# A change to a kernel

A Trainium2 kernel in raw Bass. Each change is traced through the code before it is run; then its result is given, and at the end why.

## The inputs

From the reference program:

~~~python
kernel_name = 'mk_adj_resnorm_d1_adj_r2_b3974e'
_drawn_inputs = setup_inputs
def setup_inputs(seed: int=0):
    np.random.seed(seed)
    _w = jnp.asarray
    def _rec_inputs():
        import jax
        import jax.numpy as jnp
        _gk = jax.random.key(seed)
        x = -0.0002928 + 1 * jax.random.normal(jax.random.fold_in(_gk, 1), (2048, 512), jnp.float32)
        _w = (1.0 + jnp.arange(2048, dtype=jnp.float32)) ** (-0.5)
        _w = _w / _w.mean()
        _pij = jnp.clip(0.00195312 * _w[:, None] * _w[None, :], 0.0, 1.0)
        _a = jax.random.uniform(jax.random.fold_in(_gk, 2), (2048, 2048)) < _pij
        _af = _a.astype(jnp.float32)
        adj = _af
        return (x, adj)
    x, adj = _rec_inputs()
    def _L0_gnn_setup():
        import jax, jax.numpy as jnp
        import numpy as np
        N = 2048
        D_IN = 512
        H = 16
        DH = D_IN // H
        ALPHA = 0.2
        MASK_VAL = -65500.0
        key = jax.random.key(seed)
        ks = jax.random.split(key, 7)
        x = jax.random.normal(ks[0], (N, D_IN), dtype=jnp.float32)
        adj = jax.random.randint(ks[1], (N, N), 0, 2).astype(jnp.float32)
        s = 1.0 / np.sqrt(D_IN)
        W_seq = jax.random.normal(ks[2], (D_IN, D_IN), dtype=jnp.float32) * s
        a1 = jax.random.normal(ks[3], (DH,), dtype=jnp.float32) / np.sqrt(DH)
        a2 = jax.random.normal(ks[4], (DH,), dtype=jnp.float32) / np.sqrt(DH)
        W_out = jax.random.normal(ks[5], (D_IN, D_IN), dtype=jnp.float32) * s
        b_out = jax.random.normal(ks[6], (D_IN,), dtype=jnp.float32) * 0.01
        return {'x': x, 'adj': adj, 'W_seq': W_seq, 'a1': a1, 'a2': a2, 'W_out': W_out, 'b_out': b_out}
    _L0_gnn_all = _L0_gnn_setup()
    _L0_gnn_in = {k: v for k, v in _L0_gnn_all.items() if k in ('W_seq', 'a1', 'a2', 'W_out', 'b_out')}
    del _L0_gnn_all
    return {'x': x, 'adj': adj, 'L0_gnn_W_seq': _L0_gnn_in['W_seq'], 'L0_gnn_a1': _L0_gnn_in['a1'], 'L0_gnn_a2': _L0_gnn_in['a2'], 'L0_gnn_W_out': _L0_gnn_in['W_out'], 'L0_gnn_b_out': _L0_gnn_in['b_out']}
def setup_inputs(seed=0):
    import zlib
    import numpy as np
    out = dict(_drawn_inputs(seed))
    spreads = {}
    factors = {'L0_gnn_b_out': 7.183}
    for name, (base, spread) in spreads.items():
        noise = np.random.default_rng([zlib.crc32(name.encode()), seed]).standard_normal(out[name].shape)
        drawn = base * np.exp(spread * noise) if base else spread * noise
        out[name] = jnp.asarray(drawn.astype(out[name].dtype))
    for name, factor in factors.items():
        out[name] = (out[name] * factor).astype(out[name].dtype)
    return out
~~~

## The kernel

This version passes the check below. Parts that the changes do not touch are left out, as marked.

~~~python
from contextlib import ExitStack
import concourse.bass as bass
from concourse import mybir
F32 = mybir.dt.float32
F16 = mybir.dt.float16
U32 = mybir.dt.uint32
I8 = mybir.dt.int8
F8 = mybir.dt.float8e4
ALU = mybir.AluOpType
ACT = mybir.ActivationFunctionType
AX = mybir.AxisListType
P = 128
N, D, H, DH = 2048, 512, 16, 32
NT = N // P
KT = D // P
SLOPE = 0.2
EPS = 1e-5
HW = DH + 1
VW = 2 * HW
LO = (2.0 ** 11, 1.0)
TOP = 2.0 ** 13
TINY = 2.0 ** -100
EDGE = 56.0
BASE = 64.0
RING = NT
GRP = 4
GROUPS = H // GRP
ITB = 3
BANKS = -(-NT // ITB)
BW = ITB * HW
FULL = NT // ITB * ITB
XS, STAGE = 6, 4
FIVE, SIX, SEVEN = (1, 4, 7, 10, 13), (1, 4, 6, 9, 11, 14), (1, 3, 6, 8, 10, 12, 14)
DVE_TILES = (SIX, SIX, SEVEN, SEVEN, SIX, SIX, SIX, FIVE, SIX, SIX, SIX, FIVE, SIX, SEVEN, SEVEN, SEVEN)
MID, MID_AT = (0,) + (2,) * (H - 1), 7
ROUNDS = (4, 4, 4, 4, 4, 4, 4, 4, 4, 4, 4, 4, 5, 5, 6, 0)
SPLITS = ((1, 2, 3), (4,), (5,), (6,), (7,), (8,), (9,), (10,), (11,), (12,), (13,), (14,), (15,), (), (), ())
SUMS_AT = (None, 1) + (4,) * (H - 2)
VALUES_AT = ((0, 5, 10),) + ((1,),) * (H - 1)
HIGH_AT = ((3, 8, 13),) + ((6,),) * (H - 1)
LOW_AT = ((5, 10, 14),) + ((9,),) * (H - 1)
ADJ_SUMS_AT = 6
FINISH_AT = (11, 12, 13)
LAST = 6
def round_range(h):
    first = sum(ROUNDS[:h])
    return range(first, first + ROUNDS[h])
def dve_count(h, jt):
    return sum(len(DVE_TILES[k]) for k in range(h)) + sum(j in DVE_TILES[h] for j in range(jt + 1))
def act_count(h, jt):
    return NT * h + jt + 1 - dve_count(h, jt)
def gat_kernel(nc, x, adj, W_seq, a1, a2, W_out, b_out, out):
    with ExitStack() as ctx:
        def sb(name, shape, dt):
            return ctx.enter_context(nc.sbuf_tensor(name, shape, dt))
        def sem(name):
            return ctx.enter_context(nc.semaphore(name))
        adj8 = sb("adj8", [P, NT, N], I8)
        Vp = sb("Vp", [P, H, NT, 2, VW], F16)
        acc = sb("acc", [P, NT, H * HW], F32)
        abc = sb("abc", [P, 2, N], F32)
        tring = sb("tring", [P, RING, N], I8)
        low = sb("low", [P, 2, NT * HW], F32)
        cab = sb("cab", [P, GRP, 2, NT * HW], F32)
        ab = sb("ab", [P, NT, 2 * H], F32)
        Es = sb("Es", [P, NT, 2, H], F32)
        xp = sb("xp", [P, NT, 2, HW], F32)
        vsc = sb("vsc", [P, H], F32)
        seq = acc[:].rearrange("p t (h c) -> p t h c", c=HW)
        rows = abc[:].rearrange("p r n -> p (r n)")
        xs = rows[:, 0:XS * D].rearrange("p (r n) -> p r n", r=XS)
        xT = rows[:, XS * D:(XS + 2) * D].rearrange("p (r n) -> p r n", r=2)
        aT = abc[0:H, 1, :]
        half = D // 2
        WC = half + H
        flat = Vp[:].rearrange("p h t s c -> p (h t s c)")
        HV = NT * 2 * VW
        stage = flat[:, 0:2 * STAGE * N].bitcast(F32).rearrange("p (r n) -> p r n", r=STAGE)
        Wx = flat[:, 12 * HV:].bitcast(F32)[:, 0:2 * KT * WC].rearrange("p (k s c) -> p k s c", k=KT, s=2)
# ... lines 80 to 82 left out
        ones, mx, diag, mcol = misc[:, 0:P], misc[:, 128:160], misc[:, 160:192], misc[:, 192:193]
        Mb, vinv = misc[:, 196:196 + 2 * H], misc[:, 228:228 + H]
        idf = misc[:, 372:372 + P]
        E = tring[:, NT - 1, :].bitcast(F32).rearrange("p (t s h) -> p t s h", t=NT, s=2)
# ... lines 87 to 90 left out
        a12 = adj8[:, 0, 0:8 * DH].bitcast(F32)
# ... lines 92 to 94 left out
        def pair(k):
            return free[:, 2 * k * D:2 * (k + 1) * D].rearrange("p (r n) -> p r n", r=2)
        xr, hT, zt, et, yt, ot = (pair(k) for k in range(6))
        HID = 4
# ... lines 99 to 106 left out
        sums = ctx.enter_context(nc.psum_tensor("sums", [P, BANKS, 512], F32))
        bank = [sums[:, k, :] for k in range(BANKS)]
        bank += [ctx.enter_context(nc.psum_tensor(f"bank{k}", [P, 512], F32))[:] for k in range(BANKS, 8)]
        turned_a = (bank[0], bank[1], bank[2], bank[4])
        scratch = nc.dram_tensor("a_rows", [H, N], F32, kind="Internal")
        w_loaded, a12_loaded = [sem(f"w_loaded{k}") for k in range(KT)], sem("a12_loaded")
# ... lines 113 to 116 left out
        x_turned, x_copied, seq_made, ab_copied, seq_copied = (
            sem(s) for s in ("x_turned", "x_copied", "seq_made", "ab_copied", "seq_copied"))
        adj_cast, noedge_set, adj_fixed, adj_turned = (sem(s) for s in ("adj_cast", "noedge_set", "adj_fixed", "adj_turned"))
        adj_ready = [sem("adj_ready0"), sem("adj_ready1")]
        a_turned, a_copied = sem("a_turned"), sem("a_copied")
        a_stored = [sem(f"a_stored{c}") for c in range(4)]
        ones_set, mx_part, mx_ready, mx_turned, mcol_ready, diag_ready, mx_spread, Mb_ready = (
            sem(s) for s in ("ones_set", "mx_part", "mx_ready", "mx_turned", "mcol_ready", "diag_ready", "mx_spread", "Mb_ready"))
        e_in, e_out, r_sum, r_in, r_out = (sem(s) for s in ("e_in", "e_out", "r_sum", "r_in", "r_out"))
        vsc_step, e_scaled = sem("vsc_step"), sem("e_scaled")
        xp_made, high_made, v_ready = sem("xp_made"), sem("high_made"), sem("v_ready")
        abc_loaded = [sem("abc_loaded0"), sem("abc_loaded1")]
        above, u_ready, t_ready, t_free = sem("above"), sem("u_ready"), sem("t_ready"), sem("t_free")
# ... lines 130 to 142 left out
        def x_t(t):
            return x_n[t // 2, t % 2]
        def slot(jt):
            return tring[:, jt, :]
        def slot_free(eng, h, jt):
            if h > 0:
                eng.wait_ge(t_free, NT * (h - 1) + jt + 1)
            else:
                eng.wait_ge(adj_turned, NT)
        def row(h):
            return abc[:, h % 2, :]
        def row_loaded(eng, h):
            eng.wait_ge(abc_loaded[h % 2], 16 * (h // 2 + 1) + (48 if h % 2 == 0 else 0))
        @block.sync
        def _(sp):
            def load_x(t):
                if t >= XS:
                    sp.wait_ge(x_turned, t - XS + 1)
                sp.dma_start(xs[:, t % XS, :], x_t(t)).then_inc(x_loaded[t % XS], 16)
            def load_adj(t):
                if t >= STAGE:
                    sp.wait_ge(adj_cast, t - STAGE + 1)
                sp.dma_start(stage[:, t % STAGE, :], adj_n[t // 2, t % 2]).then_inc(adj_loaded[t % STAGE], 16)
            load_x(0)
            for k in range(KT):
                sp.dma_start(Wx[:, k, :, 0:half], W_seq[k * P:(k + 1) * P, :].rearrange("p (s c) -> p s c", s=2)).then_inc(w_loaded[k], 16)
                if k == 0:
                    sp.dma_start(a12[:, 0:DH], a1.rearrange("(o d) -> o d", o=1).partition_broadcast(P)).then_inc(a12_loaded, 16)
                    sp.dma_start(a12[:, DH:2 * DH], a2.rearrange("(o d) -> o d", o=1).partition_broadcast(P)).then_inc(a12_loaded, 16)
            for t in range(1, XS - 2):
                load_x(t)
            for t in range(NT):
                load_adj(t)
                if t + XS - 2 < NT:
                    load_x(t + XS - 2)
            for c in range(4):
                sp.wait_ge(a_copied, c + 1)
                sp.dma_start(scratch[:, c * 512:(c + 1) * 512], aT[:, c * 512:(c + 1) * 512]).then_inc(a_stored[c], 16)
            sp.wait_ge(x_turned, NT)
            for c in range(4):
                sp.wait_ge(a_stored[c], 16)
                sp.dma_start(row(0)[:, c * 512:(c + 1) * 512],
                             scratch[0:1, c * 512:(c + 1) * 512].partition_broadcast(P)).then_inc(abc_loaded[0], 16)
            for h in range(1, H):
                if h == 1:
                    sp.wait_ge(seq_made, NT)
                if h >= 2:
                    sp.wait_ge(t_ready, NT * (h - 1))
                sp.dma_start(row(h), scratch[h:h + 1, :].partition_broadcast(P)).then_inc(abc_loaded[h % 2], 16)
            sp.wait_ge(t_ready, NT * (H - 1))
            sp.dma_start(Wo_sb, W_out.rearrange("(k p) n -> p k n", p=P)).then_inc(wo_loaded, 16)
            sp.wait_ge(t_free, NT * (H - 2))
            sp.dma_start(bout, b_out.rearrange("(o d) -> o d", o=1).partition_broadcast(P)).then_inc(bout_loaded, 16)
            for i in range(NT + 2):
                r = i % 2
                if i < NT:
                    if i >= 2:
                        sp.wait_ge(y_ready, i - 1)
                    sp.dma_start(xr[:, r, :], x_t(i)).then_inc(xr_loaded[r], 16)
                if i >= 2:
                    sp.wait_ge(out_ready, i - 1)
                    sp.dma_start(out_n[(i - 2) // 2, i % 2], ot[:, r, :]).then_inc(stored[r], 16)
            for q in range(2):
                sp.wait_ge(stored[q], 16 * NT // 2)
        @block.tensor
        def _(pe):
            pe.wait_ge(ident, 2)
            def turn_x(t):
                r = t % 2
                pe.wait_ge(x_loaded[t % XS], 16 * (t // XS + 1))
                if t >= 2:
                    pe.wait_ge(x_copied, t - 1)
                for k in range(KT):
                    mm = pe.transpose(bank[r][:, k * P:(k + 1) * P], xs[:, t % XS, k * P:(k + 1) * P], idf)
                mm.then_inc(x_turned, 1)
            def project(t):
                r = t % 2
                pe.wait_ge(x_copied, t + 1)
                if t >= 2:
                    pe.wait_ge(seq_copied, t - 1)
                for k in range(KT):
                    if t == 0:
                        pe.wait_ge(wa_ready, 2 * k + 2)
                    for s in range(2):
                        mm = pe.matmul(bank[2 + 2 * s + r][:, 0:WC], xT[:, r, k * P:(k + 1) * P], Wx[:, k, s, :],
                                       start=(k == 0), stop=(k == KT - 1))
                mm.then_inc(seq_made, 1)
            def turn_adj(it):
                r = it % 2
                pe.wait_ge(adj_fixed, it + 1)
                if it >= 2:
                    pe.wait_ge(adj_ready[r], it // 2)
                for q in range(NT // 2):
                    mm = pe.transpose(bank[6 + r].bitcast(F16)[:, q * P:(q + 1) * P],
                                      tring[:, it, 2 * q * P:2 * (q + 1) * P].bitcast(F16), idh)
                mm.then_inc(adj_turned, 1)
            def turn_a(tiles):
                for t in tiles:
                    mm = pe.transpose(turned_a[t // 4][0:H, t % 4 * P:(t % 4 + 1) * P], ab[:, t, 0:H], idf)
                    if t % 4 == 3:
                        mm.then_inc(a_turned, 1)
            turn_x(0)
            for t in range(NT - 1):
                turn_x(t + 1)
                project(t)
                turn_adj(t)
            pe.wait_ge(x_copied, NT)
            pe.wait_ge(ab_copied, NT // 2)
            turn_a(range(0, NT // 2))
            project(NT - 1)
            pe.wait_ge(seq_copied, NT - 1)
            turn_a(range(NT // 2, NT - 1))
            turn_adj(NT - 1)
            pe.wait_ge(ab_copied, NT)
            turn_a(range(NT - 1, NT))
            pe.wait_ge(mx_ready, 1)
            pe.wait_ge(a_copied, 1)
            pe.transpose(bank[0][0:2 * H, 0:P], mx, idf).then_inc(mx_turned, 1)
            pe.wait_ge(ones_set, 1)
            pe.wait_ge(diag_ready, 1)
            pe.wait_ge(a_copied, 2)
            pe.matmul(bank[1][:, 0:2 * H], ones[0:2 * H, :], diag[0:2 * H, :], start=True, stop=True).then_inc(mx_spread, 1)
            pe.wait_ge(a_copied, 4)
            pe.wait_ge(seq_copied, NT)
            pe.wait_ge(Mb_ready, 1)
            for s in range(2):
                pe.wait_ge(adj_ready[s], NT // 2)
            def mask_products(h, jt, tiles):
                for it in tiles:
                    b, c = it // ITB, it % ITB
                    mm = pe.matmul(bank[b][:, 0:4 * BW].rearrange("p (v c w) -> p v c w", v=4, c=ITB)[:, :, c, :],
                                   slot(jt)[:, it * P:(it + 1) * P].bitcast(F8), Vp[:, h, jt, :, :],
                                   start=(jt == 0 and c == 0), stop=(jt == NT - 1), skip_group_check=True)
                return mm
            def adj_products(s):
                it, g = s % NT, s // NT
                pe.wait_ge(v_ready, GRP * (g + 1) + 1)
                if s >= 2:
                    pe.wait_ge(adj_copied, s - 1)
                for jt in range(NT):
                    for part in range(2):
                        mm = pe.matmul(bank[6 + s % 2][:, 0:GRP * HW], adj8[:, jt, it * P:(it + 1) * P].bitcast(F8),
                                       Vp[:, GRP * g:GRP * (g + 1), jt, part, HW:VW],
                                       start=(jt == 0 and part == 0), stop=(jt == NT - 1 and part == 1))
                mm.then_inc(adj_done, 1)
            for h in range(H):
                pe.wait_ge(v_ready, h + 2 if h > 0 else 1)
# ... lines 290 to 313 left out
            for i in range(NT + 1):
                if i < NT:
# ... lines 316 to 318 left out
                    for k in range(KT):
                        mm = pe.transpose(bank[6 + i % 2][:, k * P:(k + 1) * P], hid[:, i % HID, k * P:(k + 1) * P], idl)
                    mm.then_inc(h_turned, 1)
                if i >= 1:
                    q = (i - 1) % 2
# ... lines 324 to 328 left out
                    for k in range(KT):
                        mm = pe.matmul(bank[q], hT[:, q, k * P:(k + 1) * P], Wo_sb[:, k, :],
                                       start=(k == 0), stop=(k == KT - 1))
                    mm.then_inc(z_made, 1)
        @block.scalar
        def _(act):
            def copy_x(t):
                r = t % 2
                act.wait_ge(x_turned, t + 1)
                if t >= 2:
                    act.wait_ge(seq_made, t - 1)
                act.copy(xT[:, r, :], bank[r]).then_inc(x_copied, 1)
            def cast_adj(it):
                r = it % 2
                act.wait_ge(adj_loaded[it % STAGE], 16 * (it // STAGE + 1))
                if it >= 2:
                    act.wait_ge(noedge_set, it - 1)
                act.activation(tring[:, it, :], stage[:, it % STAGE, :], ACT.Copy, bias=BASE, scale=EDGE,
                               accum_out=deg[:, r:r + 1]).then_inc(adj_cast, 1)
            def copy_adj(it):
                act.wait_ge(adj_turned, it + 1)
                turned = bank[7].bitcast(I8).rearrange("p (q i s) -> p q s i", q=NT // 2, s=2)
                act.activation(adj8[:].rearrange("p (q s) n -> p q s n", s=2)[:, :, :, it * P:(it + 1) * P],
                               turned, ACT.Copy, bias=-BASE).then_inc(adj_ready[1], 1)
            copy_x(0)
            for t in range(NT):
                if t + 1 < NT:
                    copy_x(t + 1)
                cast_adj(t)
                if t % 2 == 0 and t > 0:
                    copy_adj(t - 1)
            def copy_a(c):
                act.wait_ge(a_turned, c + 1)
                act.copy(aT[:, c * 512:(c + 1) * 512], turned_a[c][0:H, :]).then_inc(a_copied, 1)
            for c in range(4):
                copy_a(c)
            copy_adj(NT - 1)
            act.wait_ge(e_in, 1)
            act.activation(E[:, :, 1, :], E[:, :, 0, :], ACT.Exp, scale=-SLOPE).then_inc(e_out, 1)
            act.wait_ge(e_out, 1)
            act.activation(E[:, :, 0, :], E[:, :, 0, :], ACT.Exp, scale=-1.0).then_inc(e_out, 1)
            def split_high(k, tiles=slice(0, NT)):
                act.wait_ge(xp_made, k + 2 if k > 0 else tiles.stop // (NT // 2))
                for s in range(2):
                    high = act.activation(Vp[:, k, tiles, 0, s * HW:(s + 1) * HW], xp[:, tiles, s, :], ACT.Copy, scale=1.0 / LO[s])
                high.then_inc(high_made, 1)
            def copy_adj_sums(s):
                it, g = s % NT, s // NT
                act.wait_ge(adj_done, s + 1)
                act.activation(acc[:, it, GRP * HW * g:GRP * HW * (g + 1)], bank[6 + s % 2][:, 0:GRP * HW],
                               ACT.Copy).then_inc(adj_copied, 1)
            def copy_low(tiles):
                if tiles.stop <= FULL:
                    made = sums[:, tiles.start // ITB:tiles.stop // ITB, 2 * BW:4 * BW].rearrange("p b (s w) -> p s b w", s=2)
                    into = low[:, :, HW * tiles.start:HW * tiles.stop].rearrange("p s (b w) -> p s b w", w=BW)
                else:
                    made = bank[BANKS - 1][:, 2 * BW:4 * BW].rearrange("p (s w) -> p s w", s=2)[:, :, 0:HW]
                    into = low[:, :, HW * FULL:HW * NT]
                return act.activation(into, made, ACT.Copy)
            for h in range(H):
                row_loaded(act, h)
                among, behind = ([], []) if h == 0 else (list(round_range(h - 1)[:MID[h - 1]]), list(round_range(h - 1)[MID[h - 1]:]))
                for jt in range(NT):
                    if jt not in DVE_TILES[h]:
                        slot_free(act, h, jt)
                        if h == 0 and jt == NT - 1:
                            act.wait_ge(e_scaled, 2)
                        act.activation(slot(jt), row(h), ACT.Sign, bias=ab[:, jt, H + h:H + h + 1],
                                       scale=-1.0).then_inc(u_ready, 1)
                    if h == 0 and jt == 0:
                        split_high(0, slice(0, NT // 2))
# ... lines 400 to 431 left out
        def _(dve):
# ... lines 433 to 442 left out
            def fix_adj(it):
                r, rows = it % 2, tring[:, it, :].bitcast(U32)
                dve.wait_ge(adj_cast, it + 1)
                dve.tensor_scalar(noedge[:, 4 * r:4 * r + 4], deg[:, r:r + 1].to_broadcast([P, 4]), N * BASE, EDGE,
                                  ALU.is_equal, ALU.mult).then_inc(noedge_set, 1)
                dve.wait_ge(noedge_set, it + 1)
                dve.tensor_tensor(rows, rows, noedge[:, 4 * r:4 * r + 4].bitcast(U32).to_broadcast([P, N // 4]),
                                  ALU.bitwise_or).then_inc(adj_fixed, 1)
            def copy_ab(t):
                r = t % 2
                dve.wait_ge(seq_made, t + 1)
                dve.tensor_copy(ab[:, t, 0:H], bank[2 + r][:, half:WC])
                dve.tensor_scalar(ab[:, t, H:2 * H], bank[4 + r][:, half:WC], -1.0, None, ALU.mult).then_inc(ab_copied, 1)
                for s in range(2):
                    dve.tensor_reduce(nbs[:, t, s * H // 2:(s + 1) * H // 2],
                                      bank[2 + 2 * s + r][:, 0:half].rearrange("p (h d) -> p h d", d=DH), AX.X, ALU.max,
                                      apply_absolute_value=True).then_inc(mx_part, 1)
            def copy_seq(t):
                for s in range(2):
                    copied = dve.tensor_copy(seq[:, t, s * H // 2:(s + 1) * H // 2, 0:DH],
                                             bank[2 + 2 * s + t % 2][:, 0:half].rearrange("p (h d) -> p h d", d=DH))
                copied.then_inc(seq_copied, 1)
            def largest(c):
                dve.wait_ge(ab_copied, 4 * c + 4)
                dve.wait_ge(mx_part, 8 * c + 8 + 2 * c)
                dve.tensor_reduce(mxc[:, c, 0:H], ab[:, 4 * c:4 * c + 4, H:2 * H].rearrange("p t h -> p h t"), AX.X, ALU.min,
                                  negate=True).then_inc(mx_part, 1)
                dve.tensor_reduce(mxc[:, c, H:2 * H], nbs[:, 4 * c:4 * c + 4].rearrange("p t h -> p h t"), AX.X,
                                  ALU.max).then_inc(mx_part, 1)
            def copy_adj(it):
                dve.wait_ge(adj_turned, it + 1)
                turned = bank[6].bitcast(I8).rearrange("p (q i s) -> p q s i", q=NT // 2, s=2)
                dve.tensor_scalar(adj8[:].rearrange("p (q s) n -> p q s n", s=2)[:, :, :, it * P:(it + 1) * P],
                                  turned, -BASE, None, ALU.add).then_inc(adj_ready[0], 1)
            for t in range(NT):
                fix_adj(t)
                if t % 2 == 1:
                    copy_adj(t - 1)
                copy_ab(t)
                if t < NT - 1:
                    copy_seq(t)
                if t % 4 == 3:
                    largest(t // 4)
            dve.wait_ge(mx_part, 10 * (NT // 4))
            dve.tensor_reduce(mx, mxc.rearrange("p c k -> p k c"), AX.X, ALU.max).then_inc(mx_ready, 1)
            copy_seq(NT - 1)
            dve.wait_ge(mx_turned, 1)
            dve.tensor_reduce(mcol[0:2 * H, :], bank[0][0:2 * H, 0:P], AX.X, ALU.max).then_inc(mcol_ready, 1)
            dve.wait_ge(mcol_ready, 1)
            dve.tensor_scalar(diag[0:2 * H, :], idf[0:2 * H, 0:2 * H], mcol[0:2 * H, :], None, ALU.mult).then_inc(diag_ready, 1)
            dve.wait_ge(mx_spread, 1)
            dve.tensor_copy(Mb, bank[1][:, 0:2 * H]).then_inc(Mb_ready, 1)
            dve.wait_ge(Mb_ready, 1)
            Mrow = Mb[:, 0:H].unsqueeze(1).to_broadcast([P, NT, H])
            dve.tensor_tensor(E[:, :, 0, :], ab[:, :, H:2 * H], Mrow, ALU.add).then_inc(e_in, 1)
            dve.tensor_scalar(vsc[:], Mb[:, H:2 * H], TINY, None, ALU.max).then_inc(vsc_step, 1)
            dve.wait_ge(vsc_step, 1)
            dve.tensor_scalar(vsc[:].bitcast(U32), vsc[:].bitcast(U32), 0x7F800000, None, ALU.bitwise_and).then_inc(vsc_step, 1)
            dve.wait_ge(vsc_step, 2)
            dve.reciprocal(vinv, vsc[:]).then_inc(vsc_step, 1)
            dve.wait_ge(vsc_step, 3)
            dve.tensor_scalar(vinv, vinv, TOP, None, ALU.mult).then_inc(vsc_step, 1)
            dve.wait_ge(vsc_step, 4)
            dve.wait_ge(e_out, 2)
            for s in range(2):
                dve.scalar_tensor_tensor(out=Es[:, :, s, :], in0=E[:, :, s, :], scalar=LO[s],
                                         in1=vinv.unsqueeze(1).to_broadcast([P, NT, H]), op0=ALU.mult,
                                         op1=ALU.mult).then_inc(e_scaled, 1)
            dve.wait_ge(seq_copied, NT)
            dve.tensor_copy(seq[:, :, :, DH], vsc[:].unsqueeze(1).to_broadcast([P, NT, H])).then_inc(e_scaled, 1)
            dve.wait_ge(e_scaled, 3)
            def values(k, tiles=slice(0, NT)):
                n = tiles.stop - tiles.start
                dve.tensor_tensor(xp[:, tiles], seq[:, tiles, k, :].unsqueeze(2).to_broadcast([P, n, 2, HW]),
                                  Es[:, tiles, :, k:k + 1].to_broadcast([P, n, 2, HW]), ALU.mult).then_inc(xp_made, 1)
            def split_low(k, tiles=slice(0, NT)):
                dve.wait_ge(high_made, k + 2 if k > 0 else tiles.stop // (NT // 2))
                for s in range(2):
                    low = dve.scalar_tensor_tensor(out=Vp[:, k, tiles, 1, s * HW:(s + 1) * HW],
                                                   in0=Vp[:, k, tiles, 0, s * HW:(s + 1) * HW], scalar=-LO[s],
                                                   in1=xp[:, tiles, s, :], op0=ALU.mult, op1=ALU.add)
                low.then_inc(v_ready, 1)
            def join(h, tiles):
                for s in range(2):
                    if tiles.stop <= FULL:
                        high = sums[:, tiles.start // ITB:tiles.stop // ITB, s * BW:(s + 1) * BW]
                        into, lo = (t[:, HW * tiles.start:HW * tiles.stop].rearrange("p (b w) -> p b w", w=BW)
                                    for t in (cab[:, h % GRP, s], low[:, s]))
                    else:
                        high = bank[BANKS - 1][:, s * BW:s * BW + HW]
                        into, lo = cab[:, h % GRP, s, HW * FULL:], low[:, s, HW * FULL:]
                    both = dve.scalar_tensor_tensor(out=into, in0=lo, scalar=1.0 / LO[s], in1=high, op0=ALU.mult, op1=ALU.add)
                return both
            def finish(step, first, n, done, tiles=slice(0, NT)):
                nt, k = tiles.stop - tiles.start, first % GRP
                part = [cab[:, k:k + n, s, HW * tiles.start:HW * tiles.stop].rearrange("p h (t c) -> p t h c", c=HW) for s in range(2)]
                acc_h, R = seq[:, tiles, first:first + n, :], ab[:, tiles, first:first + n]
                if step == 0:
                    dve.wait_ge(adj_copied, NT * (first // GRP + 1))
                    dve.tensor_tensor(acc_h, acc_h, part[1], ALU.subtract).then_inc(fin_step, 1)
                if step == 1:
                    dve.wait_ge(r_out, 1)
                    dve.wait_ge(fin_step, 3 * done + 1)
                    dve.tensor_tensor(acc_h, acc_h, R.unsqueeze(3).to_broadcast([P, nt, n, HW]), ALU.mult).then_inc(fin_step, 1)
                if step == 2:
                    dve.wait_ge(fin_step, 3 * done + 2)
                    dve.tensor_tensor(acc_h, acc_h, part[0], ALU.add).then_inc(fin_step, 1)
            for q in range(2):
                values(0, slice(q * NT // 2, (q + 1) * NT // 2))
            for h in range(H):
                row_loaded(dve, h)
                def compare(jt):
                    slot_free(dve, h, jt)
                    dve.tensor_scalar(slot(jt), row(h), ab[:, jt, H + h:H + h + 1], -1.0,
                                      ALU.is_gt, ALU.mult).then_inc(above, 1)
# ... lines 558 to 611 left out
            for i in range(NT + 2):
# ... lines 613 to 635 left out
                if i >= 2:
# ... lines 637 to 639 left out
                    dve.tensor_scalar(ot[:, r, :], yt[:, r, :], mv[:, r, 0:1], rstd[:, r:r + 1],
                                      ALU.subtract, ALU.mult).then_inc(out_ready, 1)
        @block.gpsimd
        def _(pool):
            pool.memset(idf, 0.0).then_inc(ident0, 1)
            pool.memset(idh, 0.0).then_inc(ident0, 1)
            pool.wait_ge(ident0, 2)
            for t in (idf, idh):
                pool.affine_select(out=t, in_=t, compare_op=ALU.not_equal, fill=1.0, base=0,
                                   pattern=[[-1, P]], channel_multiplier=1).then_inc(ident, 1)
            pool.wait_ge(a12_loaded, 32)
            for k in range(KT):
                pool.wait_ge(w_loaded[k], 16)
                pool.tensor_tensor(wtmp[1][:, k].rearrange("p (s h) d -> p s h d", s=2),
                                   Wx[:, k, :, 0:half].rearrange("p s (h d) -> p s h d", d=DH),
                                   a12[:, DH:2 * DH].unsqueeze(1).unsqueeze(1).to_broadcast([P, 2, H // 2, DH]), ALU.mult).then_inc(wa_prod[1], 1)
            pool.wait_ge(t_free, NT * (H - 2))
            pool.memset(idl, 0.0).then_inc(ident_l, 1)
            pool.wait_ge(ident_l, 1)
            pool.affine_select(out=idl, in_=idl, compare_op=ALU.not_equal, fill=1.0, base=0,
                               pattern=[[-1, P]], channel_multiplier=1).then_inc(ident_l, 1)
            pool.wait_ge(rden_ready, 1)
            pool.memset(mhalf, -0.5).then_inc(mhalf_set, 1)
            def hidden(i):
                if i >= HID:
                    pool.wait_ge(h_turned, i - HID + 1)
                pool.tensor_tensor(hid[:, i % HID, :].rearrange("p (h d) -> p h d", h=H), seq[:, i, :, 0:DH],
                                   rden[:, i, :].unsqueeze(2).to_broadcast([P, H, DH]), ALU.mult).then_inc(hid_ready, 1)
            def inverse_deviation(i):
                r = i % 2
                pool.wait_ge(mv_ready, i + 1)
                if i >= 2:
                    pool.wait_ge(out_ready, i - 1)
                pool.tensor_scalar(rstd[:, r:r + 1], mv[:, r, 1:2], EPS, None, ALU.add).then_inc(v_eps, 1)
                pool.wait_ge(v_eps, i + 1)
                pool.tensor_tensor(rstd[:, r:r + 1], rstd[:, r:r + 1], mhalf, ALU.pow).then_inc(rstd_ready, 1)
            for i in range(HID):
                if i == ITB:
                    pool.wait_ge(rden_ready, 2)
                hidden(i)
            pool.wait_ge(mhalf_set, 1)
            for i in range(NT):
                if i + HID < NT:
                    hidden(i + HID)
                inverse_deviation(i)
_INS = ["x", "adj", "L0_gnn_W_seq", "L0_gnn_a1", "L0_gnn_a2", "L0_gnn_W_out", "L0_gnn_b_out"]
def kernel(**inputs):
# ... lines 687 to 692 left out
    for name in _INS:
        a = _np.ascontiguousarray(inputs[name])
        arrays[f"in_{name}_dram"] = a
        args.append(nc.dram_tensor(f"in_{name}_dram", a.shape, _mybir.dt.from_np(a.dtype), kind="ExternalInput").ap())
    args.append(nc.dram_tensor("out_0_dram", (N, D), F32, kind="ExternalOutput").ap())
# ... lines 698 to 701 left out
~~~

## The check

Each version is built for the chip and then run in the instruction-level simulator with its race detector on. The run must end, and the outputs must be finite and agree with the reference within bounds. A version can fail by a data race, a semaphore race, a deadlock, NaN or inf, wrong values, a read of memory that it has not written, or a refusal by the build. The simulator fills memory that was never written with NaN and refuses most reads of bytes that still belong to an earlier tile.

## Change 1, to the kernel above

~~~diff
--- before.py
+++ after.py
@@ -27,11 +27,11 @@
 GROUPS = H // GRP
 ITB = 3
 BANKS = -(-NT // ITB)
-BW = ITB * HW
 FULL = NT // ITB * ITB
 XS, STAGE = 6, 4
 FIVE, SIX, SEVEN = (1, 4, 7, 10, 13), (1, 4, 6, 9, 11, 14), (1, 3, 6, 8, 10, 12, 14)
 DVE_TILES = (SIX, SIX, SEVEN, SEVEN, SIX, SIX, SIX, FIVE, SIX, SIX, SIX, FIVE, SIX, SEVEN, SEVEN, SEVEN)
+TURNS = ((), (), (0,), (1,), (2,), (3,), (4, 5), (6, 7)) + tuple((t,) for t in range(8, NT))
 MID, MID_AT = (0,) + (2,) * (H - 1), 7
 ROUNDS = (4, 4, 4, 4, 4, 4, 4, 4, 4, 4, 4, 4, 5, 5, 6, 0)
 SPLITS = ((1, 2, 3), (4,), (5,), (6,), (7,), (8,), (9,), (10,), (11,), (12,), (13,), (14,), (15,), (), (), ())
@@ -60,8 +60,8 @@
         acc = sb("acc", [P, NT, H * HW], F32)
         abc = sb("abc", [P, 2, N], F32)
         tring = sb("tring", [P, RING, N], I8)
-        low = sb("low", [P, 2, NT * HW], F32)
-        cab = sb("cab", [P, GRP, 2, NT * HW], F32)
+        low = sb("low", [P, NT, VW], F32)
+        cab = sb("cab", [P, GRP, NT, VW], F32)
         ab = sb("ab", [P, NT, 2 * H], F32)
         Es = sb("Es", [P, NT, 2, H], F32)
         xp = sb("xp", [P, NT, 2, HW], F32)
@@ -118,12 +118,12 @@
             sem(s) for s in ("x_turned", "x_copied", "seq_made", "ab_copied", "seq_copied"))
         adj_cast, noedge_set, adj_fixed, adj_turned = (sem(s) for s in ("adj_cast", "noedge_set", "adj_fixed", "adj_turned"))
         adj_ready = [sem("adj_ready0"), sem("adj_ready1")]
-        a_turned, a_copied = sem("a_turned"), sem("a_copied")
+        a_turned, a_copied, row0_spread, row0_copied = (sem(s) for s in ("a_turned", "a_copied", "row0_spread", "row0_copied"))
         a_stored = [sem(f"a_stored{c}") for c in range(4)]
         ones_set, mx_part, mx_ready, mx_turned, mcol_ready, diag_ready, mx_spread, Mb_ready = (
             sem(s) for s in ("ones_set", "mx_part", "mx_ready", "mx_turned", "mcol_ready", "diag_ready", "mx_spread", "Mb_ready"))
         e_in, e_out, r_sum, r_in, r_out = (sem(s) for s in ("e_in", "e_out", "r_sum", "r_in", "r_out"))
-        vsc_step, e_scaled = sem("vsc_step"), sem("e_scaled")
+        vsc_step, scales_set, e_scaled = sem("vsc_step"), sem("scales_set"), sem("e_scaled")
         xp_made, high_made, v_ready = sem("xp_made"), sem("high_made"), sem("v_ready")
         abc_loaded = [sem("abc_loaded0"), sem("abc_loaded1")]
         above, u_ready, t_ready, t_free = sem("above"), sem("u_ready"), sem("t_ready"), sem("t_free")
@@ -152,7 +152,10 @@
         def row(h):
             return abc[:, h % 2, :]
         def row_loaded(eng, h):
-            eng.wait_ge(abc_loaded[h % 2], 16 * (h // 2 + 1) + (48 if h % 2 == 0 else 0))
+            if h == 0:
+                eng.wait_ge(row0_copied, 4)
+            else:
+                eng.wait_ge(abc_loaded[h % 2], 16 * ((h + 1) // 2))
         @block.sync
         def _(sp):
             def load_x(t):
@@ -166,9 +169,6 @@
             load_x(0)
             for k in range(KT):
                 sp.dma_start(Wx[:, k, :, 0:half], W_seq[k * P:(k + 1) * P, :].rearrange("p (s c) -> p s c", s=2)).then_inc(w_loaded[k], 16)
-                if k == 0:
-                    sp.dma_start(a12[:, 0:DH], a1.rearrange("(o d) -> o d", o=1).partition_broadcast(P)).then_inc(a12_loaded, 16)
-                    sp.dma_start(a12[:, DH:2 * DH], a2.rearrange("(o d) -> o d", o=1).partition_broadcast(P)).then_inc(a12_loaded, 16)
             for t in range(1, XS - 2):
                 load_x(t)
             for t in range(NT):
@@ -178,11 +178,8 @@
             for c in range(4):
                 sp.wait_ge(a_copied, c + 1)
                 sp.dma_start(scratch[:, c * 512:(c + 1) * 512], aT[:, c * 512:(c + 1) * 512]).then_inc(a_stored[c], 16)
-            sp.wait_ge(x_turned, NT)
             for c in range(4):
                 sp.wait_ge(a_stored[c], 16)
-                sp.dma_start(row(0)[:, c * 512:(c + 1) * 512],
-                             scratch[0:1, c * 512:(c + 1) * 512].partition_broadcast(P)).then_inc(abc_loaded[0], 16)
             for h in range(1, H):
                 if h == 1:
                     sp.wait_ge(seq_made, NT)
@@ -215,18 +212,22 @@
                 for k in range(KT):
                     mm = pe.transpose(bank[r][:, k * P:(k + 1) * P], xs[:, t % XS, k * P:(k + 1) * P], idf)
                 mm.then_inc(x_turned, 1)
-            def project(t):
+            def project(t, columns=slice(0, WC)):
                 r = t % 2
-                pe.wait_ge(x_copied, t + 1)
-                if t >= 2:
-                    pe.wait_ge(seq_copied, t - 1)
+                if columns.start == 0:
+                    pe.wait_ge(x_copied, t + 1)
+                    if t >= 2:
+                        pe.wait_ge(seq_copied, t - 1)
                 for k in range(KT):
-                    if t == 0:
+                    if t == 0 and columns.start == 0:
+                        pe.wait_ge(w_loaded[k], 16)
+                    if t == 0 and columns.start > 0:
                         pe.wait_ge(wa_ready, 2 * k + 2)
                     for s in range(2):
-                        mm = pe.matmul(bank[2 + 2 * s + r][:, 0:WC], xT[:, r, k * P:(k + 1) * P], Wx[:, k, s, :],
-                                       start=(k == 0), stop=(k == KT - 1))
-                mm.then_inc(seq_made, 1)
+                        mm = pe.matmul(bank[2 + 2 * s + r][:, columns], xT[:, r, k * P:(k + 1) * P], Wx[:, k, s, columns],
+                                       start=(k == 0 and columns.start == 0), stop=(k == KT - 1), skip_group_check=(t < 2))
+                if columns.stop == WC:
+                    mm.then_inc(seq_made, 1)
             def turn_adj(it):
                 r = it % 2
                 pe.wait_ge(adj_fixed, it + 1)
@@ -242,10 +243,17 @@
                     if t % 4 == 3:
                         mm.then_inc(a_turned, 1)
             turn_x(0)
-            for t in range(NT - 1):
+            project(0, slice(0, half))
+            turn_x(1)
+            project(1, slice(0, half))
+            turn_x(2)
+            for t in range(2):
+                project(t, slice(half, WC))
+            for t in range(2, NT - 1):
                 turn_x(t + 1)
                 project(t)
-                turn_adj(t)
+                for it in TURNS[t]:
+                    turn_adj(it)
             pe.wait_ge(x_copied, NT)
             pe.wait_ge(ab_copied, NT // 2)
             turn_a(range(0, NT // 2))
@@ -255,14 +263,20 @@
             turn_adj(NT - 1)
             pe.wait_ge(ab_copied, NT)
             turn_a(range(NT - 1, NT))
+            def spread_row0(c):
+                pe.wait_ge(a_copied, c + 1)
+                pe.matmul(turned_a[c], ones[0:1, :], aT[0:1, c * 512:(c + 1) * 512], start=True, stop=True).then_inc(row0_spread, 1)
+            pe.wait_ge(ones_set, 1)
+            spread_row0(0)
             pe.wait_ge(mx_ready, 1)
-            pe.wait_ge(a_copied, 1)
-            pe.transpose(bank[0][0:2 * H, 0:P], mx, idf).then_inc(mx_turned, 1)
-            pe.wait_ge(ones_set, 1)
+            pe.wait_ge(adj_ready[0], NT // 2)
+            pe.transpose(bank[6][0:2 * H, 0:P], mx, idf).then_inc(mx_turned, 1)
+            spread_row0(1)
             pe.wait_ge(diag_ready, 1)
-            pe.wait_ge(a_copied, 2)
-            pe.matmul(bank[1][:, 0:2 * H], ones[0:2 * H, :], diag[0:2 * H, :], start=True, stop=True).then_inc(mx_spread, 1)
-            pe.wait_ge(a_copied, 4)
+            pe.matmul(bank[6][:, 0:2 * H], ones[0:2 * H, :], diag[0:2 * H, :], start=True, stop=True).then_inc(mx_spread, 1)
+            spread_row0(2)
+            spread_row0(3)
+            pe.wait_ge(row0_copied, 4)
             pe.wait_ge(seq_copied, NT)
             pe.wait_ge(Mb_ready, 1)
             for s in range(2):
@@ -270,7 +284,7 @@
             def mask_products(h, jt, tiles):
                 for it in tiles:
                     b, c = it // ITB, it % ITB
-                    mm = pe.matmul(bank[b][:, 0:4 * BW].rearrange("p (v c w) -> p v c w", v=4, c=ITB)[:, :, c, :],
+                    mm = pe.matmul(bank[b][:, c * 2 * VW:(c + 1) * 2 * VW],
                                    slot(jt)[:, it * P:(it + 1) * P].bitcast(F8), Vp[:, h, jt, :, :],
                                    start=(jt == 0 and c == 0), stop=(jt == NT - 1), skip_group_check=True)
                 return mm
@@ -332,6 +346,8 @@
                     mm.then_inc(z_made, 1)
         @block.scalar
         def _(act):
+            act.dma_start(a12[:, 0:DH], a1.rearrange("(o d) -> o d", o=1).partition_broadcast(P)).then_inc(a12_loaded, 16)
+            act.dma_start(a12[:, DH:2 * DH], a2.rearrange("(o d) -> o d", o=1).partition_broadcast(P)).then_inc(a12_loaded, 16)
             def copy_x(t):
                 r = t % 2
                 act.wait_ge(x_turned, t + 1)
@@ -355,18 +371,27 @@
                 if t + 1 < NT:
                     copy_x(t + 1)
                 cast_adj(t)
-                if t % 2 == 0 and t > 0:
-                    copy_adj(t - 1)
+                if t > 0:
+                    for it in TURNS[t - 1]:
+                        if it % 2 == 1:
+                            copy_adj(it)
             def copy_a(c):
                 act.wait_ge(a_turned, c + 1)
                 act.copy(aT[:, c * 512:(c + 1) * 512], turned_a[c][0:H, :]).then_inc(a_copied, 1)
             for c in range(4):
                 copy_a(c)
+            def copy_row0(c):
+                act.wait_ge(row0_spread, c + 1)
+                act.copy(row(0)[:, c * 512:(c + 1) * 512], turned_a[c]).then_inc(row0_copied, 1)
             copy_adj(NT - 1)
+            copy_row0(0)
+            copy_row0(1)
             act.wait_ge(e_in, 1)
             act.activation(E[:, :, 1, :], E[:, :, 0, :], ACT.Exp, scale=-SLOPE).then_inc(e_out, 1)
             act.wait_ge(e_out, 1)
             act.activation(E[:, :, 0, :], E[:, :, 0, :], ACT.Exp, scale=-1.0).then_inc(e_out, 1)
+            copy_row0(2)
+            copy_row0(3)
             def split_high(k, tiles=slice(0, NT)):
                 act.wait_ge(xp_made, k + 2 if k > 0 else tiles.stop // (NT // 2))
                 for s in range(2):
@@ -377,14 +402,17 @@
                 act.wait_ge(adj_done, s + 1)
                 act.activation(acc[:, it, GRP * HW * g:GRP * HW * (g + 1)], bank[6 + s % 2][:, 0:GRP * HW],
                                ACT.Copy).then_inc(adj_copied, 1)
+            def by_bank(tiles):
+                return sums[:, tiles.start // ITB:tiles.stop // ITB, 0:ITB * 2 * VW].rearrange("p b (c w) -> p b c w", c=ITB)
             def copy_low(tiles):
-                if tiles.stop <= FULL:
-                    made = sums[:, tiles.start // ITB:tiles.stop // ITB, 2 * BW:4 * BW].rearrange("p b (s w) -> p s b w", s=2)
-                    into = low[:, :, HW * tiles.start:HW * tiles.stop].rearrange("p s (b w) -> p s b w", w=BW)
-                else:
-                    made = bank[BANKS - 1][:, 2 * BW:4 * BW].rearrange("p (s w) -> p s w", s=2)[:, :, 0:HW]
-                    into = low[:, :, HW * FULL:HW * NT]
-                return act.activation(into, made, ACT.Copy)
+                for s in range(2):
+                    if tiles.stop <= FULL:
+                        into = low[:, tiles, s * HW:(s + 1) * HW].rearrange("p (b c) w -> p b c w", c=ITB)
+                        made = by_bank(tiles)[:, :, :, VW + s * HW:VW + (s + 1) * HW]
+                    else:
+                        into, made = low[:, FULL, s * HW:(s + 1) * HW], bank[BANKS - 1][:, VW + s * HW:VW + (s + 1) * HW]
+                    copied = act.activation(into, made, ACT.Copy, scale=1.0 / LO[s])
+                return copied
             for h in range(H):
                 row_loaded(act, h)
                 among, behind = ([], []) if h == 0 else (list(round_range(h - 1)[:MID[h - 1]]), list(round_range(h - 1)[MID[h - 1]:]))
@@ -476,8 +504,10 @@
                                   turned, -BASE, None, ALU.add).then_inc(adj_ready[0], 1)
             for t in range(NT):
                 fix_adj(t)
-                if t % 2 == 1:
-                    copy_adj(t - 1)
+                if t > 0:
+                    for it in TURNS[t - 1]:
+                        if it % 2 == 0:
+                            copy_adj(it)
                 copy_ab(t)
                 if t < NT - 1:
                     copy_seq(t)
@@ -487,30 +517,23 @@
             dve.tensor_reduce(mx, mxc.rearrange("p c k -> p k c"), AX.X, ALU.max).then_inc(mx_ready, 1)
             copy_seq(NT - 1)
             dve.wait_ge(mx_turned, 1)
-            dve.tensor_reduce(mcol[0:2 * H, :], bank[0][0:2 * H, 0:P], AX.X, ALU.max).then_inc(mcol_ready, 1)
+            dve.tensor_reduce(mcol[0:2 * H, :], bank[6][0:2 * H, 0:P], AX.X, ALU.max).then_inc(mcol_ready, 1)
             dve.wait_ge(mcol_ready, 1)
             dve.tensor_scalar(diag[0:2 * H, :], idf[0:2 * H, 0:2 * H], mcol[0:2 * H, :], None, ALU.mult).then_inc(diag_ready, 1)
             dve.wait_ge(mx_spread, 1)
-            dve.tensor_copy(Mb, bank[1][:, 0:2 * H]).then_inc(Mb_ready, 1)
+            dve.tensor_copy(Mb, bank[6][:, 0:2 * H]).then_inc(Mb_ready, 1)
             dve.wait_ge(Mb_ready, 1)
             Mrow = Mb[:, 0:H].unsqueeze(1).to_broadcast([P, NT, H])
             dve.tensor_tensor(E[:, :, 0, :], ab[:, :, H:2 * H], Mrow, ALU.add).then_inc(e_in, 1)
-            dve.tensor_scalar(vsc[:], Mb[:, H:2 * H], TINY, None, ALU.max).then_inc(vsc_step, 1)
-            dve.wait_ge(vsc_step, 1)
-            dve.tensor_scalar(vsc[:].bitcast(U32), vsc[:].bitcast(U32), 0x7F800000, None, ALU.bitwise_and).then_inc(vsc_step, 1)
-            dve.wait_ge(vsc_step, 2)
-            dve.reciprocal(vinv, vsc[:]).then_inc(vsc_step, 1)
-            dve.wait_ge(vsc_step, 3)
-            dve.tensor_scalar(vinv, vinv, TOP, None, ALU.mult).then_inc(vsc_step, 1)
             dve.wait_ge(vsc_step, 4)
             dve.wait_ge(e_out, 2)
             for s in range(2):
                 dve.scalar_tensor_tensor(out=Es[:, :, s, :], in0=E[:, :, s, :], scalar=LO[s],
                                          in1=vinv.unsqueeze(1).to_broadcast([P, NT, H]), op0=ALU.mult,
                                          op1=ALU.mult).then_inc(e_scaled, 1)
+            dve.wait_ge(e_scaled, 2)
+            dve.wait_ge(scales_set, 1)
             dve.wait_ge(seq_copied, NT)
-            dve.tensor_copy(seq[:, :, :, DH], vsc[:].unsqueeze(1).to_broadcast([P, NT, H])).then_inc(e_scaled, 1)
-            dve.wait_ge(e_scaled, 3)
             def values(k, tiles=slice(0, NT)):
                 n = tiles.stop - tiles.start
                 dve.tensor_tensor(xp[:, tiles], seq[:, tiles, k, :].unsqueeze(2).to_broadcast([P, n, 2, HW]),
@@ -523,19 +546,16 @@
                                                    in1=xp[:, tiles, s, :], op0=ALU.mult, op1=ALU.add)
                 low.then_inc(v_ready, 1)
             def join(h, tiles):
-                for s in range(2):
-                    if tiles.stop <= FULL:
-                        high = sums[:, tiles.start // ITB:tiles.stop // ITB, s * BW:(s + 1) * BW]
-                        into, lo = (t[:, HW * tiles.start:HW * tiles.stop].rearrange("p (b w) -> p b w", w=BW)
-                                    for t in (cab[:, h % GRP, s], low[:, s]))
-                    else:
-                        high = bank[BANKS - 1][:, s * BW:s * BW + HW]
-                        into, lo = cab[:, h % GRP, s, HW * FULL:], low[:, s, HW * FULL:]
-                    both = dve.scalar_tensor_tensor(out=into, in0=lo, scalar=1.0 / LO[s], in1=high, op0=ALU.mult, op1=ALU.add)
-                return both
+                into, lo = cab[:, h % GRP, tiles, :], low[:, tiles, :]
+                if tiles.stop <= FULL:
+                    high = sums[:, tiles.start // ITB:tiles.stop // ITB, 0:ITB * 2 * VW].rearrange("p b (c w) -> p b c w", c=ITB)[:, :, :, 0:VW]
+                    into, lo = (t.rearrange("p (b c) w -> p b c w", c=ITB) for t in (into, lo))
+                else:
+                    high, into, lo = bank[BANKS - 1][:, 0:VW], cab[:, h % GRP, FULL, :], low[:, FULL, :]
+                return dve.tensor_tensor(into, lo, high, ALU.add)
             def finish(step, first, n, done, tiles=slice(0, NT)):
                 nt, k = tiles.stop - tiles.start, first % GRP
-                part = [cab[:, k:k + n, s, HW * tiles.start:HW * tiles.stop].rearrange("p h (t c) -> p t h c", c=HW) for s in range(2)]
+                part = [cab[:, k:k + n, tiles, s * HW:(s + 1) * HW].rearrange("p h t c -> p t h c") for s in range(2)]
                 acc_h, R = seq[:, tiles, first:first + n, :], ab[:, tiles, first:first + n]
                 if step == 0:
                     dve.wait_ge(adj_copied, NT * (first // GRP + 1))
@@ -653,6 +673,16 @@
                 pool.tensor_tensor(wtmp[1][:, k].rearrange("p (s h) d -> p s h d", s=2),
                                    Wx[:, k, :, 0:half].rearrange("p s (h d) -> p s h d", d=DH),
                                    a12[:, DH:2 * DH].unsqueeze(1).unsqueeze(1).to_broadcast([P, 2, H // 2, DH]), ALU.mult).then_inc(wa_prod[1], 1)
+            pool.wait_ge(Mb_ready, 1)
+            pool.tensor_scalar(vsc[:], Mb[:, H:2 * H], TINY, None, ALU.max).then_inc(vsc_step, 1)
+            pool.wait_ge(vsc_step, 1)
+            pool.tensor_scalar(vsc[:].bitcast(U32), vsc[:].bitcast(U32), 0x7F800000, None, ALU.bitwise_and).then_inc(vsc_step, 1)
+            pool.wait_ge(vsc_step, 2)
+            pool.reciprocal(vinv, vsc[:]).then_inc(vsc_step, 1)
+            pool.wait_ge(vsc_step, 3)
+            pool.tensor_scalar(vinv, vinv, TOP, None, ALU.mult).then_inc(vsc_step, 1)
+            pool.wait_ge(vsc_step, 3)
+            pool.tensor_copy(seq[:, :, :, DH], vsc[:].unsqueeze(1).to_broadcast([P, NT, H])).then_inc(scales_set, 1)
             pool.wait_ge(t_free, NT * (H - 2))
             pool.memset(idl, 0.0).then_inc(ident_l, 1)
             pool.wait_ge(ident_l, 1)
~~~

### Trace

1. The diff, in order.
- `BW` goes; `TURNS` is added to schedule adjacency transposes.
- `low` becomes [P, NT, VW] and `cab` [P, GRP, NT, VW].
- New semaphores: `row0_spread`, `row0_copied`, `scales_set`. `row_loaded` waits on `row0_copied` for head 0 and on lower counts for the later even heads.
- SP: the a1/a2 loads leave for the scalar queue; the four DRAM loads of `row(0)` and `wait_ge(x_turned, NT)` are removed.
- PE: `project` takes `columns`; tiles 0 and 1 are split; `turn_adj` follows `TURNS`; `spread_row0` is added on `turned_a` banks 0, 1, 2, 4, reading `aT`; the `mx` transpose and spread move to bank 6.
- `mask_products` uses a per-tile column layout.
- ACT: `copy_row0`, `TURNS`-driven `copy_adj`, scaled `copy_low`.
- DVE: `TURNS`-driven `copy_adj`, bank 6 reads, a single-add `join`, new `part`; the `vsc` chain leaves.
- Pool: the `vsc`/`vinv` chain and the scale column of `seq`.

2. Sizes. `low` held 2*528 = 1056 floats and now holds 16*66 = 1056. `cab` held 4*1056 and still does. No space changes. Aliases on lines 80-82, 87-90, 92-94 and 99-106 are left out and are not guessed at.

3. Is the split `project` right in PSUM? For t=0, columns 0:256 go to banks 2 and 4 with `start` at k=0, which clears the written bits of the whole bank in those quadrants, as the Trainium skill's PSUM page says. Later, columns 256:272 run with `start` false: k=0 finds clear bits and overwrites, k=1..3 accumulate. Tile 1 uses banks 3 and 5 in between. Only the second part increments `seq_made`, so `copy_ab(0)` sees both parts. The first part waits on `w_loaded[k]`, the second on `wa_ready` 2k+2. Sound.

4. Can the early order hang? PE runs turn_x(0), project(0) low part, turn_x(1), project(1) low part, turn_x(2), then the tails. ACT copies x0 and x1 with no `seq_made` wait; copy_x(2) needs `seq_made` 1, supplied by the first tail. turn_x(2) needs `x_copied` 1. turn_x(3) needs 2, and project(2) needs 3 and `seq_copied` 1. Each is reachable.

5. `TURNS`. At t=2..5 PE turns 0..3, at t=6 it turns 4 and 5, at t=7 it turns 6 and 7, then t=8..14 one each, and 15 explicitly.
turn_adj(5) needs `adj_ready[1]` 2: tile 3 is copied by ACT at t=6, behind copy_x(7), whose turn_x(7) precedes it on PE. turn_adj(6) needs `adj_ready[0]` 3: tile 4 is copied by DVE at t=7, after fix_adj(7), needing cast 7, needing x8 turned, already issued. turn_adj(14) needs `adj_ready[0]` 7: tile 12 is copied at DVE t=13. Tile 14 is copied at DVE t=15, and tile 15 by ACT after the loop. Counts end at 8 and 8. No cycle.

6. The a1/a2 loads. `a12` lies in `adj8[:, 0, 0:256]` bytes, overlapping columns of tiles 0 and 1. Those are written only after `adj_turned`, which follows PE's `wa_ready` waits, hence the weight products. Closed.

7. Bank 6. The `mx` transpose waits for `adj_ready[0]` 8, so `copy_adj(14)` has left bank 6. The spread matmul waits for `diag_ready`, which follows DVE's `mcol` read. Later adjacency products come after `Mb_ready`. Closed.

8. Banks of `spread_row0`. Each waits `a_copied` c+1, so ACT has read `turned_a[c]`; mask products wait `row0_copied` 4. On ACT the order is copy_a 0..3, copy_adj(15), row0 0 and 1, both exponentials, row0 2 and 3. PE issues spreads 0, 1 before the matrix behind `e_in`, and 2, 3 after. No cycle. The destination `abc[:, 0, :]` overlays `xs` slots 0..3, whose last PE reads precede `x_turned` 16, awaited in copy_x(15). Closed.

9. The source of `spread_row0`: `aT[0:1, c * 512:(c + 1) * 512]`, with `aT = abc[0:H, 1, :]`. Who next overwrites `abc[:, 1, :]`? `row(1)` is `abc[:, 1, :]`, and SP loads it: `sp.dma_start(row(h), scratch[h:h + 1, :].partition_broadcast(P))` with h=1. Partition 0, all 2048 columns, is shared. Which waits stand before it? `a_copied` 1..4 for the stores, `a_stored[c]` 16 for c=0..3, and `seq_made` 16. None follows a spread. `a_stored` closes the DMA reads of `aT`, but the new PE reader is another matter.

10. Does anything order it indirectly? `a_copied` 4 needs only `a_turned` 4, and turn_a(15) precedes every spread on PE. ACT's copy_a(0..3) all precede copy_row0(0), so they wait on no spread. SP therefore may issue the row 1 load while PE still waits at `mx_ready` or `diag_ready`. Spread 3 reads columns 1536:2048 only after the chain `mx_turned`, `mcol_ready`, `diag_ready` and spreads 1, 2. Conversely, no spread waits on `abc_loaded[1]`, so the write is not forced before the read either. Nothing orders the pair on any schedule. If the load wins, row 0 receives head 1's values.

11. Remaining places. `row_loaded`: h=1 waits 16, h=2 waits 16 on the other semaphore, h=3 waits 32; these match one load per row. Mask tile columns are c*132 to (c+1)*132, 396 at most, inside a bank. `copy_low` takes offsets 66 and 99 and scales by 1/LO; `join` adds the first 66. `part` slices agree.

12. Pool chain. `vsc_step` rises 1..4 with a wait before each dependent op, and `scales_set` is awaited before `values`. Column DH of `seq` is disjoint from `copy_seq`'s 0:DH. The uint32 `bitwise_and` and `reciprocal` on Pool have SBUF operands; whether the builder accepts them on this engine the Trainium skill does not say, so a refusal stays possible.

13. Weighing. The unordered pair of steps 9 and 10, PE reading `aT` against SP's DMA into `row(1)`, exists on every schedule. A build refusal of Pool's operation is only possible, and altered row 0 values would be a consequence of the same race. The race detector is expected to report the `abc` conflict first.

Verdict before the run: it fails with a data race (chance of passing: 5 in 100).

### Result

The version was refused by the build.

~~~text
AssertionError: tensor_scalar on nc.gpsimd: op0=bitwise_and and op1=bypass must each be one of bypass, add, subtract, mult, max, min, is_equal, is_gt, is_ge, is_le, is_lt, the Pool engine's TENSOR_SCALAR op set (neuron-cc: NCC_IXCG966 "Instruction engine check failed (Pool)"; a bit-vector op pair is a Vector-engine-only form there, NCC_IBIR766). not_equal and the bit-vector ops run on nc.vector.tensor_scalar; divide, pow, mod and abs_max on neither engine's tensor_scalar
  line 728, in kernel: gat_kernel(nc, *args)
  line 662, in gat_kernel: @block.gpsimd
  line 679, in _: pool.tensor_scalar(vsc[:].bitcast(U32), vsc[:].bitcast(U32), 0x7F800000, None, ALU.bitwise_and).then_inc(vsc_step, 1)
~~~

## Trying a fix

Step 12 left this refusal open; the message settles it. Pool's `tensor_scalar` takes only a listed set of operations, and `bitwise_and` is outside it. The change moved the `vsc` chain from DVE to Pool, including the line with `0x7F800000`, reported at line 679. The same slip stands two lines below: the Pool engine object has no `reciprocal`. A repair can make both on DVE, between Pool's `max` and Pool's `mult` by `TOP`, which are allowed there. DVE can do them after `e_in`, raising `vsc_step` from 1 to 3. Steps 9 and 10 found a second fault, which the refusal hid: SP's load of `row(1)` may overwrite `aT` before the four spreads read it. SP therefore also has to wait for `row0_spread` 4.

~~~diff
--- before.py
+++ after.py
@@ -184,4 +184,5 @@
                 if h == 1:
                     sp.wait_ge(seq_made, NT)
+                    sp.wait_ge(row0_spread, 4)
                 if h >= 2:
                     sp.wait_ge(t_ready, NT * (h - 1))
@@ -526,4 +527,8 @@
             Mrow = Mb[:, 0:H].unsqueeze(1).to_broadcast([P, NT, H])
             dve.tensor_tensor(E[:, :, 0, :], ab[:, :, H:2 * H], Mrow, ALU.add).then_inc(e_in, 1)
+            dve.wait_ge(vsc_step, 1)
+            dve.tensor_scalar(vsc[:].bitcast(U32), vsc[:].bitcast(U32), 0x7F800000, None, ALU.bitwise_and).then_inc(vsc_step, 1)
+            dve.wait_ge(vsc_step, 2)
+            dve.reciprocal(vinv, vsc[:]).then_inc(vsc_step, 1)
             dve.wait_ge(vsc_step, 4)
             dve.wait_ge(e_out, 2)
@@ -676,8 +681,4 @@
             pool.wait_ge(Mb_ready, 1)
             pool.tensor_scalar(vsc[:], Mb[:, H:2 * H], TINY, None, ALU.max).then_inc(vsc_step, 1)
-            pool.wait_ge(vsc_step, 1)
-            pool.tensor_scalar(vsc[:].bitcast(U32), vsc[:].bitcast(U32), 0x7F800000, None, ALU.bitwise_and).then_inc(vsc_step, 1)
-            pool.wait_ge(vsc_step, 2)
-            pool.reciprocal(vinv, vsc[:]).then_inc(vsc_step, 1)
             pool.wait_ge(vsc_step, 3)
             pool.tensor_scalar(vinv, vinv, TOP, None, ALU.mult).then_inc(vsc_step, 1)
~~~

Both operations return to the engine that accepts them, and `vsc_step` still climbs 1 to 4 in a fixed order: Pool, DVE, DVE, Pool. No wait closes a cycle, because `Mb_ready` precedes the exchange and `e_in` is raised before DVE waits. The spreads need no later SP load, so SP's added wait can be met, and it orders all reads of `aT` before the overwrite. The main risk is an alias in left-out lines that conflicts with the new order. Chance of passing: 77 in 100.

The patched version passed the check.

The pass confirms the two parts together: nothing is refused by the build, and no race is reported; the patched version was not run on a chip. It cures the fault. No printed message tests the statement that Pool "has no `reciprocal`", nor was either part tried alone. Given up is the move of two of the chain's four steps; `max`, `mult` and the scale column stay on Pool.

## Why change 1 failed

The rule comes from the message: each op of a Pool `tensor_scalar` has to be in that engine's set, and a bit-vector op belongs to the Vector engine. Before the change the chain stood on `dve`.

The second rule: a DMA may overwrite a buffer only where every earlier read of those bytes is ordered before its write. Before the change only SP's stores read `aT`, and `a_stored` closed them.

On a chip. The build refuses this version, so no program exists and nothing reaches a chip.

The trace in hindsight. Step 12 stopped short, and the wrong turn is step 13 with the verdict. Step 12 named the operation, then left its legality as "possible"; step 13 ranked it below a race, although a refusal by the build precedes any simulation. The diff printed the move from `dve.tensor_scalar` to `pool.tensor_scalar`, so the place was visible; deciding it took Pool's op set, which the message states.

Steps 9 and 10 found a real ordering gap in the printed waits, and `sp.wait_ge(row0_spread, 4)` closes it in the patched version. Whether the race detector would have reported it was not tested.

Step 11's counts for `row_loaded` (16, 16, 32) recount correctly, and so does step 2's 1056.

To carry over. When a change puts a `tensor_scalar` on Pool, check each op of the pair against Pool's set: a bit-vector op such as `bitwise_and` is refused at build, before any race can show.
